# A change to a kernel

A Trainium2 kernel in Tile for eight cores. Each change is traced through the code before it is run; then its result is given, and at the end why.

## The inputs

From the reference program:

~~~python
kernel_name = 'mk_prb_d1_jaxref_r4_004917'
~~~

The reference program's inputs, by name, type and shape, before any split over the cores:

~~~text
L0_attn_x: bfloat16 [8, 1024, 256]
L0_attn_Wg: bfloat16 [384, 256]
L0_attn_Wi: bfloat16 [384, 256]
L0_attn_conv_w: bfloat16 [384, 1, 4]
L0_attn_conv_b: bfloat16 [384]
L0_attn_lru_Wi: bfloat16 [384, 384]
L0_attn_lru_bi: bfloat16 [384]
L0_attn_lru_Wg: bfloat16 [384, 384]
L0_attn_lru_bg: bfloat16 [384]
L0_attn_lam: bfloat16 [384]
L0_attn_Wo: bfloat16 [256, 384]
L0_ffn_W_r: bfloat16 [256, 256]
L0_ffn_W_k: bfloat16 [256, 256]
L0_ffn_W_v: bfloat16 [256, 256]
L0_ffn_mu_r: bfloat16 [256]
L0_ffn_mu_k: bfloat16 [256]
~~~

## The kernel

This version passes the check below.

~~~python
import concourse.tile as tile
from concourse import mybir
from concourse.masks import make_identity
F32 = mybir.dt.float32
BF = mybir.dt.bfloat16
ACT = mybir.ActivationFunctionType
OP = mybir.AluOpType
P = 128
T = 1024
D = 256
H = 384
CH = 512
NC = T // CH
def input_shard_spec():
    return {"L0_attn_x": (("core_a", "core_b", "hbm"), None, None)}
def kernel(tc, ins, outs):
    nc = tc.nc
    out = outs[0]
    x = ins["L0_attn_x"]
    with tc.tile_pool(name="const", bufs=1) as cp, \
            tc.tile_pool(name="work", bufs=3) as wp, \
            tc.tile_pool(name="psum", bufs=8, space=tile.bass.MemoryType.PSUM) as pp:
        def ps(name="ps"):
            return pp.tile([P, CH], F32, name=name, tag="ps")
        x_sb = cp.tile([P, 8, D], BF, name="x_sb")
        xv = x[0].rearrange("(n p) d -> p n d", p=P)
        nc.sync.dma_start(out=x_sb[:, 0:4, :], in_=xv[:, 0:4, :])
        nc.scalar.dma_start(out=x_sb[:, 4:8, :], in_=xv[:, 4:8, :])
        def load_w(key, no, ni, eng):
            t = cp.tile([P, no // P, ni], BF, name="w_" + key)
            eng.dma_start(out=t[:], in_=ins[key].rearrange("(n p) d -> p n d", p=P))
            return t
        wi_n = load_w("L0_attn_Wi", H, D, nc.sync)
        wg_n = load_w("L0_attn_Wg", H, D, nc.scalar)
        li_n = load_w("L0_attn_lru_Wi", H, H, nc.sync)
        lg_n = load_w("L0_attn_lru_Wg", H, H, nc.sync)
        wk_n = load_w("L0_ffn_W_k", D, D, nc.sync)
        wr_n = load_w("L0_ffn_W_r", D, D, nc.sync)
        wv_n = load_w("L0_ffn_W_v", D, D, nc.sync)
        wo_n = load_w("L0_attn_Wo", D, H, nc.sync)
        vecs = cp.tile([32, P], BF, name="vecs")
        row = {}
        r = 0
        nc.gpsimd.memset(vecs[:], 0.0)
        for key, n in (("L0_attn_conv_b", 3), ("L0_attn_lru_bi", 3), ("L0_attn_lru_bg", 3),
                       ("L0_attn_lam", 3), ("L0_ffn_mu_r", 2), ("L0_ffn_mu_k", 2)):
            nc.gpsimd.dma_start(out=vecs[r:r + n, :], in_=ins[key].rearrange("(n p) -> n p", p=P))
            row[key] = (r, r + n)
            r += n
        cw = cp.tile([P, 3, 4], BF, name="cw")
        nc.gpsimd.dma_start(out=cw[:], in_=ins["L0_attn_conv_w"].rearrange("(n p) o k -> p n (o k)", p=P))
        ident = cp.tile([P, P], BF, name="ident")
        make_identity(nc, ident[:])
        xnT = cp.tile([P, 2, T + 1], BF, name="xnT")
        nc.vector.memset(xnT[:, :, 0:1], 0.0)
        u_sb = cp.tile([P, 3, T + 3], BF, name="u_sb")
        nc.vector.memset(u_sb[:, :, 0:3], 0.0)
        pv = pp.tile([P, 1024], BF, name="pv", tag="ps")
        nc.tensor.transpose(pv[:, 0:32], vecs[:], ident[0:32, 0:32])
        vt = cp.tile([P, 32], F32, name="vt")
        nc.vector.tensor_copy(vt[:], pv[:, 0:32])
        def vec(key):
            a, b = row[key]
            return vt[:, a:b]
        hb = cp.tile([P, 6], F32, name="hb")
        nc.vector.tensor_scalar_mul(hb[:], vt[:, 3:9], 0.5)
        sp = cp.tile([P, 3], F32, name="sp")
        nc.scalar.activation(sp[:], vec("L0_attn_lam"), ACT.Softplus)
        hs = cp.tile([P, 3], F32, name="hs")
        nc.vector.tensor_scalar_mul(hs[:], sp[:], -4.0)
        om = cp.tile([P, 4], F32, name="om")
        nc.vector.tensor_scalar(om[:], vt[:, 12:16], -1.0, 1.0, op0=OP.mult, op1=OP.add)
        eps_t = cp.tile([P, 1], F32, name="eps_t")
        nc.vector.memset(eps_t[:], 1e-5)
        cq_t = cp.tile([P, 1], F32, name="cq_t")
        nc.vector.memset(cq_t[:], 0.25 * (1.0 + 1e-6))
        stats = cp.tile([P, 8, 6], F32, name="stats")
        mv = cp.tile([P, 8, 2], F32, name="mv")
        std = cp.tile([P, 8], F32, name="std")
        rstd = cp.tile([P, 8], F32, name="rstd")
        xn = cp.tile([P, 8, D], BF, name="xn")
        for c in range(2):
            s = slice(4 * c, 4 * c + 4)
            for j in range(4 * c, 4 * c + 4):
                nc.vector.bn_stats(stats[:, j, :], x_sb[:, j, :])
                nc.vector.bn_aggr(mv[:, j, :], stats[:, j, :])
            nc.scalar.activation(std[:, s], mv[:, s, 1], ACT.Sqrt, bias=eps_t[:])
            nc.vector.reciprocal(rstd[:, s], std[:, s])
            for j in range(4 * c, 4 * c + 4):
                nc.vector.tensor_scalar(xn[:, j, :], x_sb[:, j, :], mv[:, j, 0:1], rstd[:, j:j + 1],
                                        op0=OP.subtract, op1=OP.mult)
            pt = pp.tile([P, 2, 4, P], BF, name="pt", tag="ps")
            for k in range(2):
                for j in range(4):
                    nc.tensor.transpose(pt[:, k, j, :], xn[:, 4 * c + j, k * P:(k + 1) * P], ident[:])
            o = xnT[:, :, 1 + c * CH:1 + (c + 1) * CH]
            nc.vector.tensor_copy(o, pt[:].rearrange("p k j t -> p k (j t)"))
        def wtrans(nat, no, ni, name):
            nk = ni // P
            ot = no // P
            res = cp.tile([P, nk, no], BF, name=name)
            k = 0
            while k < nk:
                kk = min(1024 // no, nk - k)
                pt = pp.tile([P, 1024], BF, name="pw", tag="ps")
                for a in range(kk):
                    for b in range(ot):
                        o0 = a * no + b * P
                        nc.tensor.transpose(pt[:, o0:o0 + P], nat[:, b, (k + a) * P:(k + a + 1) * P], ident[:])
                yield_ap = pt[:, 0:kk * no].rearrange("p (a n) -> p a n", a=kk)
                res_ap = res[:, k:k + kk, :]
                k += kk
                yield res, res_ap, yield_ap
        def simple_w(nat, no, ni, name, eng):
            for res, o, i in wtrans(nat, no, ni, name):
                if eng is nc.scalar:
                    nc.scalar.copy(o, i)
                else:
                    eng.tensor_copy(o, i)
            return res
        wiT = simple_w(wi_n, H, D, "wiT", nc.scalar)
        diag = cp.tile([P, 3, 4, P], BF, name="diag")
        cwf = cp.tile([P, 3, 4], F32, name="cwf")
        nc.gpsimd.tensor_copy(cwf[:], cw[:])
        for h in range(3):
            for k in range(4):
                nc.gpsimd.tensor_scalar_mul(diag[:, h, k, :], ident[:], cwf[:, h, k:k + 1])
        wgT = simple_w(wg_n, H, D, "wgT", nc.scalar)
        liT = simple_w(li_n, H, H, "liT", nc.scalar)
        lgT = simple_w(lg_n, H, H, "lgT", nc.vector)
        def mix_w(nat, name, key):
            a0 = row[key][0]
            for res, o, i in wtrans(nat, D, D, name):
                pass
            res2 = cp.tile([P, 2, D], BF, name=name + "p")
            for k in range(2):
                nc.vector.tensor_scalar_mul(res[:, k, :], i[:, k, :], vt[:, a0 + k:a0 + k + 1])
                nc.scalar.activation(res2[:, k, :], i[:, k, :], ACT.Copy, scale=om[:, a0 - 12 + k:a0 - 11 + k])
            return res, res2
        wkT, wkpT = mix_w(wk_n, "wkT", "L0_ffn_mu_k")
        wrT, wrpT = mix_w(wr_n, "wrT", "L0_ffn_mu_r")
        for wvT, o, i in wtrans(wv_n, D, D, "wvT"):
            nc.vector.tensor_scalar_mul(o, i, 0.5)
        woT = simple_w(wo_n, D, H, "woT", nc.scalar)
        gate = cp.tile([P, 3, T], BF, name="gate")
        y_sb = cp.tile([P, 3, T], BF, name="y_sb")
        hh = cp.tile([P, 3, T], BF, name="hh")
        gh = cp.tile([P, 3, T], BF, name="gh")
        mine = cp.tile([P, 8, D], BF, name="mine")
        rvx = cp.tile([P, 8, D], BF, name="rvx")
        def xs(k, c, sh=0):
            return xnT[:, k, 1 + c * CH - sh:1 + (c + 1) * CH - sh]
        def gate_stage(c):
            for h in range(3):
                p = ps()
                for k in range(2):
                    nc.tensor.matmul(p[:], wgT[:, k, h * P:(h + 1) * P], xs(k, c), start=(k == 0), stop=(k == 1))
                nc.scalar.activation(gate[:, h, c * CH:(c + 1) * CH], p[:], ACT.Gelu)
        def u_stage(c):
            for h in range(3):
                p = ps()
                for k in range(2):
                    nc.tensor.matmul(p[:], wiT[:, k, h * P:(h + 1) * P], xs(k, c), start=(k == 0), stop=(k == 1))
                nc.vector.tensor_copy(u_sb[:, h, 3 + c * CH:3 + (c + 1) * CH], p[:])
            for h in range(3):
                p = ps()
                for k in range(4):
                    nc.tensor.matmul(p[:], diag[:, h, k, :], u_sb[:, h, c * CH + k:c * CH + k + CH],
                                     start=(k == 0), stop=(k == 3))
                nc.scalar.activation(y_sb[:, h, c * CH:(c + 1) * CH], p[:], ACT.Identity, bias=vt[:, h:h + 1])
        def lru_stage(c):
            cs = slice(c * CH, (c + 1) * CH)
            for g in range(3):
                pr = ps()
                for k in range(3):
                    nc.tensor.matmul(pr[:], lgT[:, k, g * P:(g + 1) * P], y_sb[:, k, cs], start=(k == 0), stop=(k == 2))
                tr = wp.tile([P, CH], F32, name="tr")
                nc.scalar.activation(tr[:], pr[:], ACT.Tanh, bias=hb[:, 3 + g:4 + g], scale=0.5)
                al = wp.tile([P, CH], F32, name="al")
                nc.scalar.activation(al[:], tr[:], ACT.Exp, bias=hs[:, g:g + 1], scale=hs[:, g:g + 1])
                a2 = wp.tile([P, CH], F32, name="a2")
                nc.gpsimd.tensor_mul(a2[:], al[:], al[:])
                pi = ps()
                for k in range(3):
                    nc.tensor.matmul(pi[:], liT[:, k, g * P:(g + 1) * P], y_sb[:, k, cs], start=(k == 0), stop=(k == 2))
                ti = wp.tile([P, CH], BF, name="ti")
                nc.scalar.activation(ti[:], pi[:], ACT.Tanh, bias=hb[:, g:g + 1], scale=0.5)
                ty = wp.tile([P, CH], BF, name="ty")
                nc.vector.scalar_tensor_tensor(ty[:], ti[:], 1.0, y_sb[:, g, cs], op0=OP.add, op1=OP.mult)
                be = wp.tile([P, CH], BF, name="be")
                nc.scalar.activation(be[:], a2[:], ACT.Sqrt, bias=cq_t[:], scale=-0.25)
                xb = wp.tile([P, CH], BF, name="xb")
                nc.vector.tensor_mul(xb[:], ty[:], be[:])
                init = 0.0 if c == 0 else hh[:, g, c * CH - 1:c * CH]
                nc.vector.tensor_tensor_scan(hh[:, g, cs], al[:], xb[:], init, op0=OP.mult, op1=OP.add)
                nc.gpsimd.tensor_mul(gh[:, g, cs], hh[:, g, cs], gate[:, g, cs])
        def ffn_stage(c):
            ka = wp.tile([P, 2, CH], BF, name="ka")
            for m in range(2):
                p = ps()
                for q in range(4):
                    w = wkT if q < 2 else wkpT
                    nc.tensor.matmul(p[:], w[:, q % 2, m * P:(m + 1) * P], xs(q % 2, c, q // 2),
                                     start=(q == 0), stop=(q == 3))
                rl = wp.tile([P, CH], BF, name="rl")
                nc.scalar.activation(rl[:], p[:], ACT.Relu)
                nc.vector.tensor_mul(ka[:, m, :], rl[:], rl[:])
            for j2 in range(2):
                pr = ps()
                for jj in range(2):
                    t0 = c * CH + (2 * j2 + jj) * P
                    for q in range(4):
                        w = wrT if q < 2 else wrpT
                        sh = q // 2
                        nc.tensor.matmul(pr[:, jj * D:(jj + 1) * D], xnT[:, q % 2, 1 + t0 - sh:1 + t0 - sh + P],
                                         w[:, q % 2, :], start=(q == 0), stop=(q == 3))
                rt = wp.tile([P, 2 * D], BF, name="rt")
                nc.scalar.activation(rt[:], pr[:], ACT.Tanh, scale=0.5)
                pvv = ps()
                for jj in range(2):
                    l0 = (2 * j2 + jj) * P
                    for k in range(2):
                        nc.tensor.matmul(pvv[:, jj * D:(jj + 1) * D], ka[:, k, l0:l0 + P], wvT[:, k, :],
                                         start=(k == 0), stop=(k == 1))
                rv = wp.tile([P, 2 * D], BF, name="rv")
                nc.vector.scalar_tensor_tensor(rv[:], rt[:], 1.0, pvv[:], op0=OP.add, op1=OP.mult)
                jt = c * 4 + 2 * j2
                nc.gpsimd.tensor_add(rvx[:, jt:jt + 2, :].rearrange("p a d -> p (a d)"), rv[:],
                                     x_sb[:, jt:jt + 2, :].rearrange("p a d -> p (a d)"))
        def out_stage(c):
            for j2 in range(2):
                po = ps()
                jt = c * 4 + 2 * j2
                for jj in range(2):
                    t0 = (jt + jj) * P
                    for k in range(3):
                        nc.tensor.matmul(po[:, jj * D:(jj + 1) * D], gh[:, k, t0:t0 + P], woT[:, k, :],
                                         start=(k == 0), stop=(k == 2))
                nc.vector.tensor_add(mine[:, jt:jt + 2, :].rearrange("p a d -> p (a d)"), po[:],
                                     rvx[:, jt:jt + 2, :].rearrange("p a d -> p (a d)"))
        gate_stage(0)
        u_stage(0)
        gate_stage(1)
        u_stage(1)
        lru_stage(0)
        ffn_stage(0)
        lru_stage(1)
        ffn_stage(1)
        out_stage(0)
        out_stage(1)
        every = cp.tile([P, 8, 8, D], BF, name="every")
        ev = every[:].rearrange("p r n d -> p r (n d)")
        with tc.collective(replica_groups=[list(range(8))], shared_outs=[ev], sems=1) as cc:
            (recv,) = cc.sems
            cc.remote_dma_broadcast_einops(ev, mine[:].rearrange("p n d -> p (n d)"), remote_sem=recv,
                                           repeat="R p f -> S p R f")
            cc.wait_inc(recv, 16, acquire=[ev])
        for r in range(8):
            nc.sync.dma_start(out=out[r].rearrange("(n p) d -> p n d", p=P), in_=every[:, r, :, :])
~~~

## The check

Each version is built for the chip and then run in the instruction-level simulator with its race detector on. The run must end, and the outputs must be finite and agree with the reference within bounds. A version can fail by a data race, a semaphore race, a deadlock, NaN or inf, wrong values, a read of memory that it has not written, or a refusal by the build. The simulator fills memory that was never written with NaN and refuses most reads of bytes that still belong to an earlier tile. Tile gives a tile its slot at its first write; tiles of one tag take their slots in the order in which the code first writes them, while other ready work may be reordered; a deadlock over slots is found when the kernel is built.

## Change 1, to the kernel above

~~~diff
--- before.py
+++ after.py
@@ -1,259 +1,326 @@
 import concourse.tile as tile
 from concourse import mybir
+from concourse.libnrt import (
+    PhysicalAddress,
+    get_dma_mask_from_physical,
+    logical_to_physical_core_id,
+)
 from concourse.masks import make_identity
 F32 = mybir.dt.float32
 BF = mybir.dt.bfloat16
 ACT = mybir.ActivationFunctionType
 OP = mybir.AluOpType
+ENG = mybir.EngineType
 P = 128
 T = 1024
 D = 256
 H = 384
 CH = 512
-NC = T // CH
 def input_shard_spec():
     return {"L0_attn_x": (("core_a", "core_b", "hbm"), None, None)}
 def kernel(tc, ins, outs):
     nc = tc.nc
-    out = outs[0]
-    x = ins["L0_attn_x"]
     with tc.tile_pool(name="const", bufs=1) as cp, \
             tc.tile_pool(name="work", bufs=3) as wp, \
             tc.tile_pool(name="psum", bufs=8, space=tile.bass.MemoryType.PSUM) as pp:
-        def ps(name="ps"):
-            return pp.tile([P, CH], F32, name=name, tag="ps")
-        x_sb = cp.tile([P, 8, D], BF, name="x_sb")
-        xv = x[0].rearrange("(n p) d -> p n d", p=P)
-        nc.sync.dma_start(out=x_sb[:, 0:4, :], in_=xv[:, 0:4, :])
-        nc.scalar.dma_start(out=x_sb[:, 4:8, :], in_=xv[:, 4:8, :])
-        def load_w(key, no, ni, eng):
-            t = cp.tile([P, no // P, ni], BF, name="w_" + key)
-            eng.dma_start(out=t[:], in_=ins[key].rearrange("(n p) d -> p n d", p=P))
-            return t
-        wi_n = load_w("L0_attn_Wi", H, D, nc.sync)
-        wg_n = load_w("L0_attn_Wg", H, D, nc.scalar)
-        li_n = load_w("L0_attn_lru_Wi", H, H, nc.sync)
-        lg_n = load_w("L0_attn_lru_Wg", H, H, nc.sync)
-        wk_n = load_w("L0_ffn_W_k", D, D, nc.sync)
-        wr_n = load_w("L0_ffn_W_r", D, D, nc.sync)
-        wv_n = load_w("L0_ffn_W_v", D, D, nc.sync)
-        wo_n = load_w("L0_attn_Wo", D, H, nc.sync)
-        vecs = cp.tile([32, P], BF, name="vecs")
-        row = {}
-        r = 0
-        nc.gpsimd.memset(vecs[:], 0.0)
-        for key, n in (("L0_attn_conv_b", 3), ("L0_attn_lru_bi", 3), ("L0_attn_lru_bg", 3),
-                       ("L0_attn_lam", 3), ("L0_ffn_mu_r", 2), ("L0_ffn_mu_k", 2)):
-            nc.gpsimd.dma_start(out=vecs[r:r + n, :], in_=ins[key].rearrange("(n p) -> n p", p=P))
-            row[key] = (r, r + n)
-            r += n
-        cw = cp.tile([P, 3, 4], BF, name="cw")
-        nc.gpsimd.dma_start(out=cw[:], in_=ins["L0_attn_conv_w"].rearrange("(n p) o k -> p n (o k)", p=P))
-        ident = cp.tile([P, P], BF, name="ident")
-        make_identity(nc, ident[:])
-        xnT = cp.tile([P, 2, T + 1], BF, name="xnT")
-        nc.vector.memset(xnT[:, :, 0:1], 0.0)
-        u_sb = cp.tile([P, 3, T + 3], BF, name="u_sb")
-        nc.vector.memset(u_sb[:, :, 0:3], 0.0)
-        pv = pp.tile([P, 1024], BF, name="pv", tag="ps")
-        nc.tensor.transpose(pv[:, 0:32], vecs[:], ident[0:32, 0:32])
-        vt = cp.tile([P, 32], F32, name="vt")
-        nc.vector.tensor_copy(vt[:], pv[:, 0:32])
-        def vec(key):
-            a, b = row[key]
-            return vt[:, a:b]
-        hb = cp.tile([P, 6], F32, name="hb")
-        nc.vector.tensor_scalar_mul(hb[:], vt[:, 3:9], 0.5)
-        sp = cp.tile([P, 3], F32, name="sp")
-        nc.scalar.activation(sp[:], vec("L0_attn_lam"), ACT.Softplus)
-        hs = cp.tile([P, 3], F32, name="hs")
-        nc.vector.tensor_scalar_mul(hs[:], sp[:], -4.0)
-        om = cp.tile([P, 4], F32, name="om")
-        nc.vector.tensor_scalar(om[:], vt[:, 12:16], -1.0, 1.0, op0=OP.mult, op1=OP.add)
-        eps_t = cp.tile([P, 1], F32, name="eps_t")
-        nc.vector.memset(eps_t[:], 1e-5)
-        cq_t = cp.tile([P, 1], F32, name="cq_t")
-        nc.vector.memset(cq_t[:], 0.25 * (1.0 + 1e-6))
-        stats = cp.tile([P, 8, 6], F32, name="stats")
-        mv = cp.tile([P, 8, 2], F32, name="mv")
-        std = cp.tile([P, 8], F32, name="std")
-        rstd = cp.tile([P, 8], F32, name="rstd")
-        xn = cp.tile([P, 8, D], BF, name="xn")
-        for c in range(2):
-            s = slice(4 * c, 4 * c + 4)
-            for j in range(4 * c, 4 * c + 4):
-                nc.vector.bn_stats(stats[:, j, :], x_sb[:, j, :])
-                nc.vector.bn_aggr(mv[:, j, :], stats[:, j, :])
-            nc.scalar.activation(std[:, s], mv[:, s, 1], ACT.Sqrt, bias=eps_t[:])
-            nc.vector.reciprocal(rstd[:, s], std[:, s])
-            for j in range(4 * c, 4 * c + 4):
-                nc.vector.tensor_scalar(xn[:, j, :], x_sb[:, j, :], mv[:, j, 0:1], rstd[:, j:j + 1],
-                                        op0=OP.subtract, op1=OP.mult)
-            pt = pp.tile([P, 2, 4, P], BF, name="pt", tag="ps")
+        mine = cp.tile([P, 8, D], BF, name="mine")
+        every = cp.tile([P, 8, 8 * D], BF, name="every")
+        with tc.collective(replica_groups=[list(range(8))], shared_outs=[every[:]], sems=3) as cc:
+            with tc.manual_schedule(engines={ENG.PE, ENG.Activation, ENG.DVE, ENG.Pool}):
+                body(tc, nc, ins, outs[0], cp, wp, pp, mine, every, cc)
+def body(tc, nc, ins, out, cp, wp, pp, mine, every, cc):
+    x = ins["L0_attn_x"]
+    def ps(name="ps"):
+        return pp.tile([P, CH], F32, name=name, tag="ps")
+    def psb(name="psb"):
+        return pp.tile([P, 2 * CH], BF, name=name, tag="ps")
+    x_sb = cp.tile([P, 8, D], BF, name="x_sb")
+    xv = x[0].rearrange("(n p) d -> p n d", p=P)
+    lam_c = cp.tile([P, 3], BF, name="lam_c")
+    cw = cp.tile([P, 3, 4], BF, name="cw")
+    vecs = cp.tile([16, P], BF, name="vecs")
+    def load_w(key, no, ni, eng):
+        t = cp.tile([P, no // P, ni], BF, name="w_" + key)
+        eng.dma_start(out=t[:], in_=ins[key].rearrange("(n p) d -> p n d", p=P))
+        return t
+    row = {}
+    r = 0
+    for key, n in (("conv_b", 3), ("lru_bi", 3), ("lru_bg", 3), ("mu_r", 2), ("mu_k", 2)):
+        row[key] = (r, r + n)
+        r += n
+    def load_vec(eng, key, full):
+        a, b = row[key]
+        eng.dma_start(out=vecs[a:b, :], in_=ins[full].rearrange("(n p) -> n p", p=P))
+    nc.sync.dma_start(out=x_sb[:, 0:2, :], in_=xv[:, 0:2, :])
+    nc.scalar.dma_start(out=x_sb[:, 2:4, :], in_=xv[:, 2:4, :])
+    wi_n = load_w("L0_attn_Wi", H, D, nc.sync)
+    nc.scalar.dma_start(out=x_sb[:, 4:8, :], in_=xv[:, 4:8, :])
+    wg_n = load_w("L0_attn_Wg", H, D, nc.sync)
+    lg_n = load_w("L0_attn_lru_Wg", H, H, nc.sync)
+    li_n = load_w("L0_attn_lru_Wi", H, H, nc.sync)
+    wk_n = load_w("L0_ffn_W_k", D, D, nc.sync)
+    wr_n = load_w("L0_ffn_W_r", D, D, nc.sync)
+    wv_n = load_w("L0_ffn_W_v", D, D, nc.sync)
+    wo_n = load_w("L0_attn_Wo", D, H, nc.sync)
+    ident = cp.tile([P, P], BF, name="ident")
+    make_identity(nc, ident[:])
+    nc.gpsimd.dma_start(out=lam_c[:], in_=ins["L0_attn_lam"].rearrange("(n p) -> p n", p=P))
+    nc.gpsimd.dma_start(out=cw[:], in_=ins["L0_attn_conv_w"].rearrange("(n p) o k -> p n (o k)", p=P))
+    load_vec(nc.gpsimd, "conv_b", "L0_attn_conv_b")
+    load_vec(nc.gpsimd, "lru_bi", "L0_attn_lru_bi")
+    load_vec(nc.gpsimd, "lru_bg", "L0_attn_lru_bg")
+    load_vec(nc.gpsimd, "mu_r", "L0_ffn_mu_r")
+    load_vec(nc.gpsimd, "mu_k", "L0_ffn_mu_k")
+    xnT = cp.tile([P, 2, T + 1], BF, name="xnT")
+    nc.vector.memset(xnT[:, :, 0:1], 0.0)
+    u_sb = cp.tile([P, 3, T + 3], BF, name="u_sb")
+    nc.vector.memset(u_sb[:, :, 0:3], 0.0)
+    eps_t = cp.tile([P, 1], F32, name="eps_t")
+    nc.vector.memset(eps_t[:], 1e-5)
+    cq_t = cp.tile([P, 1], F32, name="cq_t")
+    nc.vector.memset(cq_t[:], 0.25 * (1.0 + 1e-6))
+    stats = cp.tile([P, 8, 6], F32, name="stats")
+    mv = cp.tile([P, 8, 2], F32, name="mv")
+    std = cp.tile([P, 8], F32, name="std")
+    rstd = cp.tile([P, 8], F32, name="rstd")
+    xn = cp.tile([P, 8, D], BF, name="xn")
+    def ln_stats(c):
+        s = slice(4 * c, 4 * c + 4)
+        for j in range(4 * c, 4 * c + 4):
+            nc.vector.bn_stats(stats[:, j, :], x_sb[:, j, :])
+        for j in range(4 * c, 4 * c + 4):
+            nc.vector.bn_aggr(mv[:, j, :], stats[:, j, :])
+        nc.scalar.activation(std[:, s], mv[:, s, 1], ACT.Sqrt, bias=eps_t[:])
+        nc.vector.reciprocal(rstd[:, s], std[:, s])
+    def ln_norm(c):
+        for j in range(4 * c, 4 * c + 4):
+            nc.vector.tensor_scalar(xn[:, j, :], x_sb[:, j, :], mv[:, j, 0:1], rstd[:, j:j + 1],
+                                    op0=OP.subtract, op1=OP.mult)
+    def x_trans(c):
+        pt = pp.tile([P, 2, 4, P], BF, name="pt", tag="ps")
+        for k in range(2):
+            for j in range(4):
+                nc.tensor.transpose(pt[:, k, j, :], xn[:, 4 * c + j, k * P:(k + 1) * P], ident[:])
+        o = xnT[:, :, 1 + c * CH:1 + (c + 1) * CH]
+        nc.vector.tensor_copy(o, pt[:].rearrange("p k j t -> p k (j t)"))
+    def w_trans(nat, no, ni, name, evac):
+        nk, ot = ni // P, no // P
+        res = cp.tile([P, nk, no], BF, name=name)
+        k = 0
+        while k < nk:
+            kk = min(1024 // no, nk - k)
+            pt = psb("pw")
+            for a in range(kk):
+                for b in range(ot):
+                    o0 = a * no + b * P
+                    nc.tensor.transpose(pt[:, o0:o0 + P], nat[:, b, (k + a) * P:(k + a + 1) * P], ident[:])
+            evac(res[:, k:k + kk, :], pt[:, 0:kk * no].rearrange("p (a n) -> p a n", a=kk))
+            k += kk
+        return res
+    def ev_act(o, i):
+        nc.scalar.copy(o, i)
+    def ev_dve(o, i):
+        nc.vector.tensor_copy(o, i)
+    gate = cp.tile([P, 3, T], BF, name="gate")
+    y_sb = cp.tile([P, 3, T], BF, name="y_sb")
+    hh = cp.tile([P, 3, T], BF, name="hh")
+    gh = cp.tile([P, 3, T], BF, name="gh")
+    rvx = cp.tile([P, 8, D], BF, name="rvx")
+    ka = cp.tile([P, 2, T], BF, name="ka")
+    rt = cp.tile([P, 8, D], BF, name="rt")
+    def cs_(c):
+        return slice(c * CH, (c + 1) * CH)
+    def xs(k, c, sh=0):
+        return xnT[:, k, 1 + c * CH - sh:1 + (c + 1) * CH - sh]
+    def u_mm(c, h):
+        p = ps("pu")
+        for k in range(2):
+            nc.tensor.matmul(p[:], wiT[:, k, h * P:(h + 1) * P], xs(k, c), start=(k == 0), stop=(k == 1))
+        nc.vector.tensor_copy(u_sb[:, h, 3 + c * CH:3 + (c + 1) * CH], p[:])
+    def gate_mm(c, h):
+        p = ps("pg")
+        for k in range(2):
+            nc.tensor.matmul(p[:], wgT[:, k, h * P:(h + 1) * P], xs(k, c), start=(k == 0), stop=(k == 1))
+        nc.scalar.activation(gate[:, h, cs_(c)], p[:], ACT.Gelu)
+    def conv_mm(c, h):
+        p = ps("pc")
+        for k in range(4):
+            nc.tensor.matmul(p[:], diag[:, h, k, :], u_sb[:, h, c * CH + k:c * CH + k + CH],
+                             start=(k == 0), stop=(k == 3))
+        nc.scalar.activation(y_sb[:, h, cs_(c)], p[:], ACT.Identity, bias=vt[:, h:h + 1])
+    al, a2, be, ty = {}, {}, {}, {}
+    def lru(c, g, sq_eng):
+        pr = ps("pr")
+        for k in range(3):
+            nc.tensor.matmul(pr[:], lgT[:, k, g * P:(g + 1) * P], y_sb[:, k, cs_(c)], start=(k == 0), stop=(k == 2))
+        pi = ps("pi")
+        for k in range(3):
+            nc.tensor.matmul(pi[:], liT[:, k, g * P:(g + 1) * P], y_sb[:, k, cs_(c)], start=(k == 0), stop=(k == 2))
+        tr = wp.tile([P, CH], F32, name="tr", bufs=2)
+        nc.scalar.activation(tr[:], pr[:], ACT.Tanh, bias=hb[:, 3 + g:4 + g], scale=0.5)
+        al[c, g] = wp.tile([P, CH], F32, name="al", bufs=6)
+        nc.scalar.activation(al[c, g][:], tr[:], ACT.Exp, bias=hs[:, g:g + 1], scale=hs[:, g:g + 1])
+        a2[c, g] = wp.tile([P, CH], F32, name="a2", bufs=3)
+        sq_eng.tensor_mul(a2[c, g][:], al[c, g][:], al[c, g][:])
+        ti = wp.tile([P, CH], BF, name="ti", bufs=3)
+        nc.scalar.activation(ti[:], pi[:], ACT.Tanh, bias=hb[:, g:g + 1], scale=0.5)
+        ty[c, g] = wp.tile([P, CH], BF, name="ty", bufs=4)
+        nc.vector.scalar_tensor_tensor(ty[c, g][:], ti[:], 1.0, y_sb[:, g, cs_(c)], op0=OP.add, op1=OP.mult)
+    def beta(c, g):
+        be[c, g] = wp.tile([P, CH], BF, name="be", bufs=4)
+        nc.scalar.activation(be[c, g][:], a2[c, g][:], ACT.Sqrt, bias=cq_t[:], scale=-0.25)
+    def scan(c, g, lo, n, gh_eng):
+        xb = wp.tile([P, n], BF, name="xb", tag="xb", bufs=3)
+        nc.vector.tensor_mul(xb[:], ty[c, g][:, lo:lo + n], be[c, g][:, lo:lo + n])
+        t0 = c * CH + lo
+        init = 0.0 if t0 == 0 else hh[:, g, t0 - 1:t0]
+        nc.vector.tensor_tensor_scan(hh[:, g, t0:t0 + n], al[c, g][:, lo:lo + n], xb[:], init,
+                                     op0=OP.mult, op1=OP.add)
+        gh_eng.tensor_mul(gh[:, g, t0:t0 + n], hh[:, g, t0:t0 + n], gate[:, g, t0:t0 + n])
+    def k_mm(c, m):
+        p = ps("pk")
+        for q in range(4):
+            w = wkT if q < 2 else wkpT
+            nc.tensor.matmul(p[:], w[:, q % 2, m * P:(m + 1) * P], xs(q % 2, c, q // 2),
+                             start=(q == 0), stop=(q == 3))
+        rl = wp.tile([P, CH], BF, name="rl", bufs=2)
+        nc.scalar.activation(rl[:], p[:], ACT.Relu)
+        nc.vector.tensor_mul(ka[:, m, cs_(c)], rl[:], rl[:])
+    def r_mm(jp):
+        pr = ps("prr")
+        for jj in range(2):
+            t0 = (2 * jp + jj) * P
+            for q in range(4):
+                w = wrT if q < 2 else wrpT
+                sh = q // 2
+                nc.tensor.matmul(pr[:, jj * D:(jj + 1) * D], xnT[:, q % 2, 1 + t0 - sh:1 + t0 - sh + P],
+                                 w[:, q % 2, :], start=(q == 0), stop=(q == 3))
+        nc.scalar.activation(rt[:, 2 * jp:2 * jp + 2, :].rearrange("p a d -> p (a d)"), pr[:], ACT.Tanh, scale=0.5)
+    def v_mm(jp, add_eng):
+        pv = ps("pvv")
+        for jj in range(2):
+            t0 = (2 * jp + jj) * P
             for k in range(2):
-                for j in range(4):
-                    nc.tensor.transpose(pt[:, k, j, :], xn[:, 4 * c + j, k * P:(k + 1) * P], ident[:])
-            o = xnT[:, :, 1 + c * CH:1 + (c + 1) * CH]
-            nc.vector.tensor_copy(o, pt[:].rearrange("p k j t -> p k (j t)"))
-        def wtrans(nat, no, ni, name):
-            nk = ni // P
-            ot = no // P
-            res = cp.tile([P, nk, no], BF, name=name)
-            k = 0
-            while k < nk:
-                kk = min(1024 // no, nk - k)
-                pt = pp.tile([P, 1024], BF, name="pw", tag="ps")
-                for a in range(kk):
-                    for b in range(ot):
-                        o0 = a * no + b * P
-                        nc.tensor.transpose(pt[:, o0:o0 + P], nat[:, b, (k + a) * P:(k + a + 1) * P], ident[:])
-                yield_ap = pt[:, 0:kk * no].rearrange("p (a n) -> p a n", a=kk)
-                res_ap = res[:, k:k + kk, :]
-                k += kk
-                yield res, res_ap, yield_ap
-        def simple_w(nat, no, ni, name, eng):
-            for res, o, i in wtrans(nat, no, ni, name):
-                if eng is nc.scalar:
-                    nc.scalar.copy(o, i)
-                else:
-                    eng.tensor_copy(o, i)
-            return res
-        wiT = simple_w(wi_n, H, D, "wiT", nc.scalar)
-        diag = cp.tile([P, 3, 4, P], BF, name="diag")
-        cwf = cp.tile([P, 3, 4], F32, name="cwf")
-        nc.gpsimd.tensor_copy(cwf[:], cw[:])
-        for h in range(3):
-            for k in range(4):
-                nc.gpsimd.tensor_scalar_mul(diag[:, h, k, :], ident[:], cwf[:, h, k:k + 1])
-        wgT = simple_w(wg_n, H, D, "wgT", nc.scalar)
-        liT = simple_w(li_n, H, H, "liT", nc.scalar)
-        lgT = simple_w(lg_n, H, H, "lgT", nc.vector)
-        def mix_w(nat, name, key):
-            a0 = row[key][0]
-            for res, o, i in wtrans(nat, D, D, name):
-                pass
-            res2 = cp.tile([P, 2, D], BF, name=name + "p")
+                nc.tensor.matmul(pv[:, jj * D:(jj + 1) * D], ka[:, k, t0:t0 + P], wvT[:, k, :],
+                                 start=(k == 0), stop=(k == 1))
+        rv = wp.tile([P, 2 * D], BF, name="rv", bufs=2)
+        nc.vector.scalar_tensor_tensor(rv[:], rt[:, 2 * jp:2 * jp + 2, :].rearrange("p a d -> p (a d)"), 1.0, pv[:],
+                                       op0=OP.add, op1=OP.mult)
+        add_eng.tensor_add(rvx[:, 2 * jp:2 * jp + 2, :].rearrange("p a d -> p (a d)"), rv[:],
+                           x_sb[:, 2 * jp:2 * jp + 2, :].rearrange("p a d -> p (a d)"))
+    def o_mm(jp):
+        po = ps("po")
+        for jj in range(2):
+            t0 = (2 * jp + jj) * P
+            for k in range(3):
+                nc.tensor.matmul(po[:, jj * D:(jj + 1) * D], gh[:, k, t0:t0 + P], woT[:, k, :],
+                                 start=(k == 0), stop=(k == 2))
+        nc.vector.tensor_add(mine[:, 2 * jp:2 * jp + 2, :].rearrange("p a d -> p (a d)"), po[:],
+                             rvx[:, 2 * jp:2 * jp + 2, :].rearrange("p a d -> p (a d)"))
+    def send(i, j0, j1):
+        src = mine[:, j0:j1, :].rearrange("p a d -> p (a d)")
+        for arm in tc.SwitchCoreId([ENG.Pool, ENG.SP]):
+            rank = arm.logical % 8
+            root = logical_to_physical_core_id(arm.logical - rank, arm.node_id_4)
+            if rank != 0:
+                pa = PhysicalAddress.from_phys(root, node_id=arm.node_id_4)
+                cc.remote_dma(every[:, rank, j0 * D:j1 * D], src, remote_sem=cc.sems[i], pid=pa.pnc,
+                              routing_id=pa.rid, dma_engine_mask=get_dma_mask_from_physical(arm.pa.phys, root))
+            else:
+                inc = 0
+                for q in range(1, 8):
+                    ph = logical_to_physical_core_id(arm.logical + q, arm.node_id_4)
+                    inc += get_dma_mask_from_physical(ph, root).bit_count()
+                if i == 0:
+                    cc.wait_entry_barrier(synchronizes=[every[:]])
+                cc.wait_inc(cc.sems[i], inc, acquire=[every[:, :, j0 * D:j1 * D]])
+                nc.sync.dma_start(out=out[0].rearrange("(n p) d -> p n d", p=P)[:, j0:j1, :], in_=mine[:, j0:j1, :])
+                for q in range(1, 8):
+                    nc.sync.dma_start(out=out[q].rearrange("(n p) d -> p n d", p=P)[:, j0:j1, :],
+                                      in_=every[:, q, j0 * D:j1 * D].rearrange("p (n d) -> p n d", d=D))
+    lamf = cp.tile([P, 3], F32, name="lamf")
+    sp = cp.tile([P, 3], F32, name="sp")
+    hs = cp.tile([P, 3], F32, name="hs")
+    ln_stats(0)
+    ln_norm(0)
+    wiT = w_trans(wi_n, H, D, "wiT", ev_act)
+    x_trans(0)
+    nc.vector.tensor_copy(lamf[:], lam_c[:])
+    nc.scalar.activation(sp[:], lamf[:], ACT.Softplus)
+    nc.vector.tensor_scalar_mul(hs[:], sp[:], -4.0)
+    diag = cp.tile([P, 3, 4, P], BF, name="diag")
+    cwf = cp.tile([P, 3, 4], F32, name="cwf")
+    nc.gpsimd.tensor_copy(cwf[:], cw[:])
+    for h in range(3):
+        for k in range(4):
+            nc.gpsimd.tensor_scalar_mul(diag[:, h, k, :], ident[:], cwf[:, h, k:k + 1])
+    for h in range(3):
+        u_mm(0, h)
+    pvt = psb("pvt")
+    nc.tensor.transpose(pvt[:, 0:16], vecs[:], ident[0:16, 0:16])
+    vt = cp.tile([P, 16], F32, name="vt")
+    nc.vector.tensor_copy(vt[:], pvt[:, 0:16])
+    hb = cp.tile([P, 6], F32, name="hb")
+    nc.vector.tensor_scalar_mul(hb[:], vt[:, 3:9], 0.5)
+    om = cp.tile([P, 4], F32, name="om")
+    nc.vector.tensor_scalar(om[:], vt[:, 9:13], -1.0, 1.0, op0=OP.mult, op1=OP.add)
+    ln_stats(1)
+    wgT = w_trans(wg_n, H, D, "wgT", ev_act)
+    for h in range(3):
+        gate_mm(0, h)
+    ln_norm(1)
+    lgT = w_trans(lg_n, H, H, "lgT", ev_act)
+    for h in range(3):
+        conv_mm(0, h)
+    x_trans(1)
+    liT = w_trans(li_n, H, H, "liT", ev_dve)
+    for h in range(3):
+        u_mm(1, h)
+    for h in range(3):
+        gate_mm(1, h)
+    for g in range(3):
+        lru(0, g, nc.gpsimd)
+    def mix_w(nat, name, a0):
+        res2 = cp.tile([P, 2, D], BF, name=name + "p")
+        def ev(o, i):
             for k in range(2):
-                nc.vector.tensor_scalar_mul(res[:, k, :], i[:, k, :], vt[:, a0 + k:a0 + k + 1])
-                nc.scalar.activation(res2[:, k, :], i[:, k, :], ACT.Copy, scale=om[:, a0 - 12 + k:a0 - 11 + k])
-            return res, res2
-        wkT, wkpT = mix_w(wk_n, "wkT", "L0_ffn_mu_k")
-        wrT, wrpT = mix_w(wr_n, "wrT", "L0_ffn_mu_r")
-        for wvT, o, i in wtrans(wv_n, D, D, "wvT"):
-            nc.vector.tensor_scalar_mul(o, i, 0.5)
-        woT = simple_w(wo_n, D, H, "woT", nc.scalar)
-        gate = cp.tile([P, 3, T], BF, name="gate")
-        y_sb = cp.tile([P, 3, T], BF, name="y_sb")
-        hh = cp.tile([P, 3, T], BF, name="hh")
-        gh = cp.tile([P, 3, T], BF, name="gh")
-        mine = cp.tile([P, 8, D], BF, name="mine")
-        rvx = cp.tile([P, 8, D], BF, name="rvx")
-        def xs(k, c, sh=0):
-            return xnT[:, k, 1 + c * CH - sh:1 + (c + 1) * CH - sh]
-        def gate_stage(c):
-            for h in range(3):
-                p = ps()
-                for k in range(2):
-                    nc.tensor.matmul(p[:], wgT[:, k, h * P:(h + 1) * P], xs(k, c), start=(k == 0), stop=(k == 1))
-                nc.scalar.activation(gate[:, h, c * CH:(c + 1) * CH], p[:], ACT.Gelu)
-        def u_stage(c):
-            for h in range(3):
-                p = ps()
-                for k in range(2):
-                    nc.tensor.matmul(p[:], wiT[:, k, h * P:(h + 1) * P], xs(k, c), start=(k == 0), stop=(k == 1))
-                nc.vector.tensor_copy(u_sb[:, h, 3 + c * CH:3 + (c + 1) * CH], p[:])
-            for h in range(3):
-                p = ps()
-                for k in range(4):
-                    nc.tensor.matmul(p[:], diag[:, h, k, :], u_sb[:, h, c * CH + k:c * CH + k + CH],
-                                     start=(k == 0), stop=(k == 3))
-                nc.scalar.activation(y_sb[:, h, c * CH:(c + 1) * CH], p[:], ACT.Identity, bias=vt[:, h:h + 1])
-        def lru_stage(c):
-            cs = slice(c * CH, (c + 1) * CH)
-            for g in range(3):
-                pr = ps()
-                for k in range(3):
-                    nc.tensor.matmul(pr[:], lgT[:, k, g * P:(g + 1) * P], y_sb[:, k, cs], start=(k == 0), stop=(k == 2))
-                tr = wp.tile([P, CH], F32, name="tr")
-                nc.scalar.activation(tr[:], pr[:], ACT.Tanh, bias=hb[:, 3 + g:4 + g], scale=0.5)
-                al = wp.tile([P, CH], F32, name="al")
-                nc.scalar.activation(al[:], tr[:], ACT.Exp, bias=hs[:, g:g + 1], scale=hs[:, g:g + 1])
-                a2 = wp.tile([P, CH], F32, name="a2")
-                nc.gpsimd.tensor_mul(a2[:], al[:], al[:])
-                pi = ps()
-                for k in range(3):
-                    nc.tensor.matmul(pi[:], liT[:, k, g * P:(g + 1) * P], y_sb[:, k, cs], start=(k == 0), stop=(k == 2))
-                ti = wp.tile([P, CH], BF, name="ti")
-                nc.scalar.activation(ti[:], pi[:], ACT.Tanh, bias=hb[:, g:g + 1], scale=0.5)
-                ty = wp.tile([P, CH], BF, name="ty")
-                nc.vector.scalar_tensor_tensor(ty[:], ti[:], 1.0, y_sb[:, g, cs], op0=OP.add, op1=OP.mult)
-                be = wp.tile([P, CH], BF, name="be")
-                nc.scalar.activation(be[:], a2[:], ACT.Sqrt, bias=cq_t[:], scale=-0.25)
-                xb = wp.tile([P, CH], BF, name="xb")
-                nc.vector.tensor_mul(xb[:], ty[:], be[:])
-                init = 0.0 if c == 0 else hh[:, g, c * CH - 1:c * CH]
-                nc.vector.tensor_tensor_scan(hh[:, g, cs], al[:], xb[:], init, op0=OP.mult, op1=OP.add)
-                nc.gpsimd.tensor_mul(gh[:, g, cs], hh[:, g, cs], gate[:, g, cs])
-        def ffn_stage(c):
-            ka = wp.tile([P, 2, CH], BF, name="ka")
-            for m in range(2):
-                p = ps()
-                for q in range(4):
-                    w = wkT if q < 2 else wkpT
-                    nc.tensor.matmul(p[:], w[:, q % 2, m * P:(m + 1) * P], xs(q % 2, c, q // 2),
-                                     start=(q == 0), stop=(q == 3))
-                rl = wp.tile([P, CH], BF, name="rl")
-                nc.scalar.activation(rl[:], p[:], ACT.Relu)
-                nc.vector.tensor_mul(ka[:, m, :], rl[:], rl[:])
-            for j2 in range(2):
-                pr = ps()
-                for jj in range(2):
-                    t0 = c * CH + (2 * j2 + jj) * P
-                    for q in range(4):
-                        w = wrT if q < 2 else wrpT
-                        sh = q // 2
-                        nc.tensor.matmul(pr[:, jj * D:(jj + 1) * D], xnT[:, q % 2, 1 + t0 - sh:1 + t0 - sh + P],
-                                         w[:, q % 2, :], start=(q == 0), stop=(q == 3))
-                rt = wp.tile([P, 2 * D], BF, name="rt")
-                nc.scalar.activation(rt[:], pr[:], ACT.Tanh, scale=0.5)
-                pvv = ps()
-                for jj in range(2):
-                    l0 = (2 * j2 + jj) * P
-                    for k in range(2):
-                        nc.tensor.matmul(pvv[:, jj * D:(jj + 1) * D], ka[:, k, l0:l0 + P], wvT[:, k, :],
-                                         start=(k == 0), stop=(k == 1))
-                rv = wp.tile([P, 2 * D], BF, name="rv")
-                nc.vector.scalar_tensor_tensor(rv[:], rt[:], 1.0, pvv[:], op0=OP.add, op1=OP.mult)
-                jt = c * 4 + 2 * j2
-                nc.gpsimd.tensor_add(rvx[:, jt:jt + 2, :].rearrange("p a d -> p (a d)"), rv[:],
-                                     x_sb[:, jt:jt + 2, :].rearrange("p a d -> p (a d)"))
-        def out_stage(c):
-            for j2 in range(2):
-                po = ps()
-                jt = c * 4 + 2 * j2
-                for jj in range(2):
-                    t0 = (jt + jj) * P
-                    for k in range(3):
-                        nc.tensor.matmul(po[:, jj * D:(jj + 1) * D], gh[:, k, t0:t0 + P], woT[:, k, :],
-                                         start=(k == 0), stop=(k == 2))
-                nc.vector.tensor_add(mine[:, jt:jt + 2, :].rearrange("p a d -> p (a d)"), po[:],
-                                     rvx[:, jt:jt + 2, :].rearrange("p a d -> p (a d)"))
-        gate_stage(0)
-        u_stage(0)
-        gate_stage(1)
-        u_stage(1)
-        lru_stage(0)
-        ffn_stage(0)
-        lru_stage(1)
-        ffn_stage(1)
-        out_stage(0)
-        out_stage(1)
-        every = cp.tile([P, 8, 8, D], BF, name="every")
-        ev = every[:].rearrange("p r n d -> p r (n d)")
-        with tc.collective(replica_groups=[list(range(8))], shared_outs=[ev], sems=1) as cc:
-            (recv,) = cc.sems
-            cc.remote_dma_broadcast_einops(ev, mine[:].rearrange("p n d -> p (n d)"), remote_sem=recv,
-                                           repeat="R p f -> S p R f")
-            cc.wait_inc(recv, 16, acquire=[ev])
-        for r in range(8):
-            nc.sync.dma_start(out=out[r].rearrange("(n p) d -> p n d", p=P), in_=every[:, r, :, :])
+                nc.vector.tensor_scalar_mul(o[:, k, :], i[:, k, :], vt[:, 9 + a0 + k:10 + a0 + k])
+                nc.vector.tensor_scalar_mul(res2[:, k, :], i[:, k, :], om[:, a0 + k:a0 + k + 1])
+        return w_trans(nat, D, D, name, ev), res2
+    wkT, wkpT = mix_w(wk_n, "wkT", 2)
+    for h in range(3):
+        conv_mm(1, h)
+    for g in range(3):
+        beta(0, g)
+    for m in range(2):
+        k_mm(0, m)
+    for g in range(3):
+        scan(0, g, 0, CH, nc.gpsimd)
+    for g in range(3):
+        lru(1, g, nc.vector if g == 2 else nc.gpsimd)
+    wrT, wrpT = mix_w(wr_n, "wrT", 0)
+    wvT = w_trans(wv_n, D, D, "wvT", lambda o, i: nc.vector.tensor_scalar_mul(o, i, 0.5))
+    for m in range(2):
+        k_mm(1, m)
+    woT = w_trans(wo_n, D, H, "woT", ev_dve)
+    for jp in range(2):
+        r_mm(jp)
+    for jp in range(2):
+        v_mm(jp, nc.gpsimd)
+    for jp in range(2, 4):
+        r_mm(jp)
+    for g in range(3):
+        beta(1, g)
+    for jp in range(2):
+        o_mm(jp)
+    for g in range(3):
+        scan(1, g, 0, CH // 2, nc.vector)
+    for jp in range(2, 4):
+        v_mm(jp, nc.gpsimd)
+    send(0, 0, 4)
+    o_mm(2)
+    send(1, 4, 6)
+    for g in range(3):
+        scan(1, g, CH // 2, CH // 2, nc.vector)
+    o_mm(3)
+    send(2, 6, 8)
~~~

### Trace

1. Hunks in diff order.
 - Imports and header: adds the `libnrt` names and `ENG`, drops `NC`.
 - `kernel`: allocates `mine` and `every` ([P, 8, 2048] BF) first, opens a collective with `sems=3` and a `manual_schedule` over PE, Activation, DVE and Pool, and calls `body`.
 - Loads: `vecs` shrinks from [32, P] to [16, P] and its memset goes; `lam` moves to `lam_c` [P, 3]; the DMAs are re-queued.
 - LayerNorm becomes functions, and `w_trans` with an `evac` argument replaces the generator `wtrans`; `psb` and `ps` share PSUM tag `ps`, 8 slots.
 - Stages: per-`h` and per-`g` functions; tags `tr` 2, `al` 6, `a2` 3, `ti` 3, `ty` 4, `be` 4, `xb` 3, `rl` 2, `rv` 2; `ka` and `rt` become whole const tiles.
 - `send`: the broadcast becomes three sends to the rank 0 core, which alone stores `out`.
 - Tail: the new instruction order.

2. Row map of `vecs`. The loop `for key, n in (("conv_b", 3), ("lru_bi", 3), ("lru_bg", 3), ("mu_r", 2), ("mu_k", 2))` gives conv_b 0:3, lru_bi 3:6, lru_bg 6:9, mu_r 9:11, mu_k 11:13. The five `load_vec` calls write exactly those rows, so rows 0 to 12 are written. Rows 13, 14 and 15 are a question: who writes them? The old `nc.gpsimd.memset(vecs[:], 0.0)` is removed and no other printed line names `vecs` as an output.

3. The reader is `nc.tensor.transpose(pvt[:, 0:16], vecs[:], ident[0:16, 0:16])`. `vecs[:]` is all 16 partitions and 128 columns, and the contraction runs over 16 partitions. Three of them, 3 × 128 × 2 = 768 bytes, are never written. The pool has `bufs=1` and the tile has its own tag, so no earlier tile supplies those bytes; the simulator has NaN there. The Trainium skill describes the PE transpose as a matmul with `transpose_mode` on, data against identity.

4. How far the bytes travel. Pure data movement would put NaN into `pvt` columns 13 to 15 only, then into `vt` columns 13 to 15 through `nc.vector.tensor_copy(vt[:], pvt[:, 0:16])`. The later readers use `vt[:, 3:9]`, `vt[:, 9:13]`, `vt[:, h:h + 1]` and at most `vt[:, 12:13]`, so those columns would feed no output. Arithmetic against identity would make 0 × NaN and spoil all 16 columns, reaching `hb`, `om` and the conv bias. In both cases the read of unwritten memory itself has happened, at the transpose, on every core and schedule.

5. Index changes around the vectors. mu_k has `a0` = 2: `vt[:, 9 + a0 + k]` reads 11 and 12, `om[:, 2]` and `om[:, 3]` derive from the same columns. mu_r has `a0` = 0: 9 and 10, `om` 0 and 1. `hb` columns 0 to 2 are lru_bi and 3 to 5 are lru_bg, matching `hb[:, g:g + 1]` for `pi` and `hb[:, 3 + g:4 + g]` for `pr`. These agree.

6. `lam_c` is loaded through `"(n p) -> p n"`: the source's last dimension steps 128 elements. The Trainium skill's DMA page says a strided last dim lowers to one descriptor per element; that makes 384 short ones, a speed cost, not an address fault. Whether the builder objects is not shown.

7. Weight transposes. `no` = 384 gives `kk` = min(2, nk): `wiT` in one trip (768 columns), `lgT` in trips of 2 and 1. `woT` has `no` = 256, nk = 3, kk = 3, 768 columns. Each fits 1024 BF, one 2 KiB bank. `mix_w` has kk = 2, so its inner `k` loop covers the whole result. The evacuations are DVE or ACT, both allowed to read PSUM.

8. Work slots under program order. `al`: three from chunk 0 and three from chunk 1, six slots, no reuse. `a2`: `lru(0, 0..2)` fills three, `beta(0, g)` reads them, and only then does `lru(1, 0)` want a slot. `ty`: three, read by `scan(0, g)` before `lru(1)`; the fourth is spare and the reused ones are already released. `be` behaves alike. In chunk 1 both half scans read the same `al`, `ty`, `be`, and no later tile of those tags exists. Each wait points backwards in program order, so no slot cycle forms.

9. PSUM slots. The ninth `ps` tile waits for the evacuation of the first, which every function issues right after its matmuls. `r_mm` opens two column groups one after the other in one bank: the jj = 0 group finishes before jj = 1 starts, so clearing bits loses nothing, as the Trainium skill's PSUM page has `first_mm` clear bits and not data. Pool operands (`rv`, `x_sb`, `al`, `hh`, `gate` among them) are all SBUF.

10. Token order. `scan(1, g, 0, 256)` writes `hh` 512:768 from `hh` 511; the second half starts from `hh` 767. `o_mm(2)` reads `gh` 512:768 and `rvx` blocks 4 and 5, which `v_mm(2)` produced; `o_mm(3)` follows the second half. `u_mm(1, h)` precedes `conv_mm(1, h)`, and `conv_mm(0, h)` needs only columns 0 to 514. `rt` and `ka` are written before each `v_mm`.

11. `send`. For (0, 4), (4, 6), (6, 8), rank r writes `every[:, r, j0 * D:j1 * D]` on the root: disjoint by rank and by piece. Each piece has its own semaphore, and the root sums seven mask bit counts before reading. Slot 0 of `every` is never read; the root stores `mine`. How the masks map to increments and how the entry handshake is lowered is left out, so nothing is concluded. Ranks 1 to 7 store no `out`; which copies the check compares is also left out.

12. Weighing. Steps 5 and 7 to 10 close. Steps 6 and 11 hold only unseen behaviour. Steps 2 and 3 hold a certain fault: three rows of `vecs` have no writer while the transpose reads all 16, early in the run and before any send. Spread of NaN into outputs would be its consequence and come later. The forecast is a failure by reading memory never written; the small chance of passing is that the simulator moves the NaN columns harmlessly.

Verdict before the run: it reads memory that it has not written, or goes out of bounds (chance of passing: 10 in 100).

### Result

The version produced NaN or inf.

~~~text
concourse.bass_interp.WorkerFailure: Worker process crashed during simulation: 1 (exit code 1), 2 (exit code 1), 3 (exit code 1), 4 (exit code 1), 5 (exit code 1), 6 (exit code 1), 7 (exit code 1), 8 (exit code 1)
Worker 1 raised bass_rust.NonfiniteError: pvt_231 has 384 nan elements, 18.75%
(The other workers' errors are in this exception's `raised`, and on stderr.)
~~~

## Trying a fix

Trace steps 2 to 4 found it: unwritten rows 13 to 15 of `vecs` become NaN columns of `pvt`. Those are 3 × 128 = 384 elements, 18.75% of the 128 × 16 = 2048 transposed. Restoring the deleted memset supplies the rows and keeps the transpose's count even.

~~~diff
--- before.py
+++ after.py
@@ -40,4 +40,5 @@
     cw = cp.tile([P, 3, 4], BF, name="cw")
     vecs = cp.tile([16, P], BF, name="vecs")
+    nc.gpsimd.memset(vecs[:], 0.0)
     def load_w(key, no, ni, eng):
         t = cp.tile([P, no // P, ni], BF, name="w_" + key)
~~~

The memset writes all 16 rows first, and Tile orders the five loads of rows 0 to 12 behind it, so `pvt` becomes finite. No tile, slot or semaphore is added, and Pool waits for nothing new that could form a cycle. The remaining risk lies past the transpose: the three sends, their mask counts and the entry handshake have not yet run, and only rank 0 stores `out`. That risk is moderate. Chance of passing: 77 in 100.

The patched version passed the check.

The pass confirms that with rows 13 to 15 zeroed the transpose is accepted, and the sends, counts and root-only store pass as built; the patched version was not run on a chip. The patch cures the fault. It gives up one part of the change, the dropped memset, so the five `load_vec` DMAs again wait for a fill whose rows 0 to 12 they overwrite. Another place to mend is the transpose, which could read only the 13 written rows.

## Why change 1 failed

The rule comes from the code and the check's NaN fill: a row that the transpose reads needs a writer where a later instruction reads the column that it becomes, as the copy into `vt` reads all 16 columns of `pvt` here, even if nothing uses what that copy makes of it. In the passing kernel the same full-tile read was safe, because `nc.gpsimd.memset(vecs[:], 0.0)` filled the tile before the loads.

Only the checker objects to these rows: on a chip the stray bytes would land in `vt` columns 13 to 15, and the later readers stop at column 12. That rests on the transpose moving data unchanged, which is not run on a chip.

The trace in hindsight. The cause was reached at steps 2 and 3. The message settles step 4's open choice: the simulator moved the data and did not spread NaN over all 16 columns.

Step 12 is false in "Spread of NaN into outputs would be its consequence and come later": with the data only moved, columns 13 to 15 feed no output, and the check stopped on NaN in `pvt` itself. The way to pass that its last clause names was not open: the simulator did move the three columns without spreading them, and the version still failed. The forecast kind also missed: the unwritten rows were reported as NaN in `pvt`, not as a read of unwritten memory.

Step 9 is false in "which every function issues right after its matmuls": in `lru` the three `pi` matmuls come between the `pr` matmuls and the evacuation of `pr`. The slots still close.

Steps 6 and 11 rested on left-out behaviour. The patched version keeps both constructions and passes, which clears them in the simulator only.

To carry over. When a change removes a memset over a packed tile, count the rows the loads fill against the rows that any later instruction reads, even if what it makes of the extra rows is never used.
